# A change to a kernel

A Trainium2 kernel in raw Bass. Each change is traced through the code before it is run; then its result is given, and at the end why.

## The inputs

From the reference program:

~~~python
kernel_name = 'mk_hybrid_d1_jaxref_r8_e5d653'
~~~

The reference program's inputs, by name, type and shape:

~~~text
L0_attn_a_x: float32 [4, 1024, 128]
L0_attn_a_qkv_w: float32 [384, 128]
L0_attn_a_qkv_b: float32 [384]
L0_attn_a_out_w: float32 [128, 128]
L0_attn_a_out_b: float32 [128]
L0_attn_b_Wq_down: float32 [128, 1024]
L0_attn_b_Wk_down: float32 [128, 1024]
L0_attn_b_Wv_down: float32 [128, 1024]
L0_attn_b_Wq_up_c: float32 [64, 4]
L0_attn_b_Wq_up_e: float32 [64, 4]
L0_attn_b_Wk_up_c: float32 [64, 4]
L0_attn_b_Wk_up_e: float32 [64, 4]
L0_attn_b_Wv_up: float32 [64, 8]
L0_attn_b_Wc: float32 [128, 128]
L0_ffn_W_exp: float32 [128, 512]
L0_ffn_b_exp: float32 [512]
L0_ffn_up_weights: float32 [9, 256, 2, 2]
L0_ffn_up_bias: float32 [512]
L0_ffn_down_weights: float32 [9, 256, 2, 2]
L0_ffn_W_con: float32 [512, 128]
L0_ffn_b_con: float32 [128]
L0_ffn_down_bias: float32 [128]
~~~

## The kernel

This version passes the check below. Parts that the changes do not touch are left out, as marked.

~~~python
from contextlib import ExitStack
import numpy as np
import concourse.bass as bass
from concourse import mybir
P = 128
B = 4
T = 1024
D = 128
H = 16
DH = D // H
HG = 4
G = H // HG
KT = T // P
CH = 512
CT = CH // P
NC = T // CH
HID = 512
HC = HID // P
STAGES = 9
LAT = 64
VW = DH + 1
SPLIT = 3
R_SPLIT = SPLIT * SPLIT * DH
R_BIAS = 3 * KT
R_MAX = R_SPLIT + R_BIAS
R_ALL = R_MAX + SPLIT
LEAD = 16
ROWS_LAG = 6
SIDES = 3
EPS = 1e-5
SCALE = float(np.float32(1.0) / np.sqrt(np.float32(DH)))
BIG = 1e30
F32 = mybir.dt.float32
BF16 = mybir.dt.bfloat16
ALU = mybir.AluOpType
ACT = mybir.ActivationFunctionType
AX_X = mybir.AxisListType.X
def attention_plan(causal):
    steps, pieces = [], []
    for qc in range(NC):
        for kb in range(KT):
            lo = max(0, kb * P - qc * CH) if causal else 0
            if lo < CH:
                steps.append((qc, kb, lo))
    for h in range(HG):
        for qt in range(KT):
            for half in range(NC):
                width = min(CH, (qt + 1) * P - half * CH) if causal else CH
                if width > 0:
                    at = qt * P - half * CH
                    pieces.append((h, qt, half, width, at if 0 <= at < width else None))
    return steps, pieces
def build(nc, x, out, wqkv, bqk, bv, wout_a, bout, ident, identb, alibi_q, alibi_k, dist, mask,
          down_t, up, sign, cos, sin, wout_b, w_exp, b_exp, up_w, up_bias, down_w, w_con_t, b_con,
          down_bias):
    ctx = ExitStack()
    with ctx:
        def sb(name, shape, dt=F32):
            return ctx.enter_context(nc.sbuf_tensor(name, shape, dt))
        def sem(name):
            return ctx.enter_context(nc.semaphore(name))
        def sems(name, n):
            return [sem(f"{name}{i}") for i in range(n)]
        def dram(name, shape, dt):
            return nc.dram_tensor(name, shape, dt, kind="Internal").ap()
        X = sb("X", [P, B * KT, D])
        O = sb("O", [P, B * KT, D])
        V = sb("V", [P, B, KT, H * VW])
        QA = sb("QA", [R_ALL, G, HG, T], BF16)
        KA = sb("KA", [R_ALL, G, HG, T], BF16)
        VR = sb("VR", [P, G, KT, HG * VW])
        DIST = sb("DIST", [P, H, P], BF16)
        MASK = sb("MASK", [P, 2, P], BF16)
        IDB = sb("IDB", [P, P], BF16)
        ID = sb("ID", [P, P])
        MX = sb("MX", [P, 2, HG * KT, NC])
        NM = sb("NM", [P, 3, HG * KT])
        MP = sb("MP", [P, 2, SPLIT, HG * KT], BF16)
        MT = sb("MT", [SPLIT * HG * KT, G, P], BF16)
        OT = sb("OT", [P, NC, CH])
        RD = sb("RD", [P, 2, CT * HG])
        WQKV = sb("WQKV", [P, 3, D])
        BQK = sb("BQK", [P, 2])
        BV = sb("BV", [P, D])
        WOUT = sb("WOUT", [P, 2, D])
        BOUT = sb("BOUT", [P, D])
        WB = sb("WB", [P, 5, D])
        UP = sb("UP", [P, 5, DH])
        SIGN = sb("SIGN", [P, DH])
        BD = sb("BD", [P, 5, 2, DH])
        COS = sb("COS", [P, T])
        SIN = sb("SIN", [P, T])
        WUP = sb("WUP", [P, HID])
        BUP = sb("BUP", [P, HC])
        UPB = sb("UPB", [P, HC])
        WDNT = sb("WDNT", [P, HID])
        WDN = sb("WDN", [P, HC, D])
        BEFF = sb("BEFF", [1, HID])
        FB = sb("FB", [P, 2, D])
        HALF = sb("HALF", [P, CT])
        CHAIN = 10 * CH
        WORK = sb("WORK", [P, 2 * CHAIN])
        ROT = WDNT
        SPL = sb("SPL", [P, 2, 2, SPLIT, CH], BF16)
        STATS = sb("STATS", [P, 2, CT, 6])
        MV = sb("MV", [P, 2, CT, 2])
        VE = sb("VE", [P, 2, CT])
        RS = sb("RS", [P, 2, CT])
        def work(j, at, n=1):
            return WORK[:, j * CHAIN + at * CH:j * CHAIN + (at + n) * CH]
        xn = [work(j, 0) for j in range(2)]
        xt = [work(j, 1) for j in range(2)]
        os_ = [work(j, 2) for j in range(2)]
        ott = [work(j, 3) for j in range(2)]
        gel = [work(j, 4, HC) for j in range(2)]
        q32 = [(work(j, 8), os_[j]) for j in range(2)]
        rest = [(work(j, 9), ott[j]) for j in range(2)]
        PR = WORK[:, 0:4 * 2 * CH].rearrange("p (s h q) -> p s h q", s=4, h=2)
        DOWN = O[:, 0:3 * 8, :].rearrange("p (k j) c -> p k j c", k=3)
        at = 8 * CH
        WST = WORK[:, at:at + 4 * CH].rearrange("p (b w) -> p b w", b=2)
        TMP = WORK[:, at + 4 * CH:at + 6 * CH].rearrange("p (b w) -> p b w", b=4)
        YW = WORK[:, at + 6 * CH:at + 8 * CH].rearrange("p (b w) -> p b w", b=2)
        YB = WORK[:, at + 8 * CH:at + 10 * CH].rearrange("p (b w) -> p b w", b=2)
        YC = WORK[:, at + 10 * CH:at + 12 * CH].rearrange("p (b w) -> p b w", b=2)
        PS = ctx.enter_context(nc.psum_tensor("PS", [P, 8, CH], F32))
        SM_BANK, OT_BANK = 4, 7
        qs = [dram(f"qs{i}", [B, SPLIT, DH, H, T], BF16) for i in range(2)]
        ks = [dram(f"ks{i}", [B, SPLIT, DH, H, T], BF16) for i in range(2)]
        x_in = sem("x_in")
        consts_in = sem("consts_in")
        bias_rows_in = sem("bias_rows_in")
        phase = sem("phase")
        setup = sem("setup")
        apart = sem("apart")
        fold = sem("fold")
        folded_pe = sem("folded_pe")
        bfly_in = sems("bfly_in", 2)
        bfly = sem("bfly")
        out_sem = sem("out_sem")
        block = ctx.enter_context(nc.Block())
        ENGINES = 5
        X_LOADS = B + 4
        def wait_apart(e, s, value):
            e.wait_ge(s, value)
            e.sem_inc(apart, 1)
        def end_phase(e, n):
            e.drain().then_inc(phase, 1)
            e.wait_ge(phase, ENGINES * n)
        class Chunks:
            def __init__(self, name, layer, attended, ffn, project):
                self.layer, self.attended, self.ffn, self.project = layer, attended, ffn, project
                self.norms = 2 if ffn and project is not None else 1
                self.turns = self.norms + attended
                self.first_wide = HC if ffn else 0
                self.projections = (0 if project is None else (2 if project == 0 else 4))
                self.wides = self.first_wide + self.projections
                self.split = 3 if project == 0 else 4
                self.lag = 2 if ffn else 1
                self.last_xt = [gel[j][:, 0:CH] if ffn else xt[j] for j in range(2)]
                def two(signal, used=True):
                    return sems(f"{name}_{signal}", 2) if used else None
                self.o_copied = two("o_copied", attended)
                self.x_biased = two("x_biased", attended and layer == 0)
                self.ffn_biased = two("ffn_biased", ffn)
                self.x_added = two("x_added", attended)
                self.stats_done = two("stats_done")
                self.mv_done = two("mv_done")
                self.var_ready = two("var_ready")
                self.rstd_ready = two("rstd_ready")
                self.xn_ready = two("xn_ready")
                self.turn_full = two("turn_full")
                self.turn_free = two("turn_free")
                self.y_full = two("y_full", attended)
                self.y_used = two("y_used", attended)
                self.d_full = two("d_full", ffn)
                self.d_used = two("d_used", ffn)
                self.v_full = two("v_full", project is not None)
                self.v_used = two("v_used", project is not None)
                self.wide_full = two("wide_full")
                self.gelu_done = two("gelu_done", ffn)
                self.proj_used = two("proj_used", project is not None)
                self.split_step = two("split_step", project is not None)
                self.parts_done = two("parts_done", project is not None)
                self.stored = two("stored", project is not None)
        CA = Chunks("pa", 0, 0, 0, 0)
        CB = Chunks("pb", 0, 1, 1, 1)
        CC = Chunks("pc", 1, 1, 1, None)
        def slots(e, c, slot):
            def at(it, k, lag):
                if isinstance(it, int):
                    n = NC * it + k - lag
                    return divmod(n, NC) if 0 <= n < NC * B else None
                back, j = divmod(k - lag, NC)
                return (it + back if back else it), j
            def batch(it):
                for k in range(NC):
                    where = (at(it, k, 0), at(it, k, 1) if c.ffn else None,
                             at(it, k, c.lag) if c.project is not None else None)
                    if any(w is not None for w in where):
                        slot(*where)
            batch(0)
            with e.Fori(1, B) as it:
                batch(it)
            batch(B)
        def bank(j, i):
            return PS[:, 4 * j + i, :]
        def tile0(it, j):
            return it * KT + j * CT
        def blocks(it, j, n=CT, first=0):
            at = tile0(it, j) + first
            return slice(at, at + n) if isinstance(it, int) else bass.ds(at, n)
        def block_of(it):
            return slice(it, it + 1) if isinstance(it, int) else bass.ds(it, 1)
        def chunks_pe(pe, c):
            def turn(it, j, i, src):
                pe.wait_ge(c.turn_free[j], it * c.turns + (i + 1))
                for t in range(CT):
                    mm = pe.transpose(bank(j, 0)[:, t * P:(t + 1) * P], src[:, t * P:(t + 1) * P], ID[:, :])
                mm.then_inc(c.turn_full[j], 1)
            def normed(it, j, k):
                pe.wait_ge(c.xn_ready[j], it * c.norms + (k + 1))
                turn(it, j, c.attended + k, xn[j])
            def wide(it, j, n, lhs, rhs):
                m, own = (n - 2, 1) if n >= 2 else (n - 2 + c.wides, 0)
                if m < c.first_wide:
                    pe.wait_ge(c.gelu_done[j], it * HC + (own * HC + m + 1))
                else:
                    pe.wait_ge(c.proj_used[j], it * c.projections
                               + (own * c.projections + m - c.first_wide + 1))
                pe.matmul(bank(j, 2 + n % 2), lhs, rhs, start=True, stop=True).then_inc(c.wide_full[j], 1)
            def rows(it, j, src, weights, full):
                for t in range(CT):
                    mm = pe.matmul(bank(j, 1)[:, t * P:(t + 1) * P], src[:, t * P:(t + 1) * P], weights,
                                   start=True, stop=True)
                mm.then_inc(full[j], 1)
            weights, VALUES = (WQKV, 2) if c.project == 0 else (WB, 4)
            def do(part, step, *more):
                if part:
                    step(*part, *more)
            def attended(it, j):
                pe.wait_ge(c.o_copied[j], it + 1)
                turn(it, j, 0, os_[j])
            def out_projection(it, j):
                pe.wait_ge(c.turn_free[j], it * c.turns + 2)
                pe.wait_ge(c.d_used[j], it + 1)
                rows(it, j, ott[j], WOUT[:, c.layer, :], c.y_full)
            def expand(it, j, n):
                if n == 0:
                    pe.wait_ge(c.turn_free[j], it * c.turns + (c.attended + 2))
                wide(it, j, n, WUP[:, n * P:(n + 1) * P], xt[j])
            def contract(it, j, tiles):
                if tiles[0] == 0:
                    if c.v_used is not None:
                        pe.wait_ge(c.v_used[j], it + 1)
                    pe.wait_ge(c.y_used[j], it + 2)
                    pe.wait_ge(c.gelu_done[j], it * HC + 2 * HC)
                for t in tiles:
                    for n in range(HC):
                        mm = pe.matmul(bank(j, 1)[:, t * P:(t + 1) * P],
                                       gel[j][:, n * CH + t * P:n * CH + (t + 1) * P],
                                       WDN[:, n, :], start=(n == 0), stop=(n == HC - 1))
                if tiles[-1] == CT - 1:
                    mm.then_inc(c.d_full[j], 1)
            def project(it, j, k):
                if k == 0:
                    pe.wait_ge(c.turn_free[j], it * c.turns + (c.turns + 1))
                wide(it, j, c.first_wide + k, weights[:, k, :], c.last_xt[j])
            def values(it, j):
                pe.wait_ge(c.v_used[j], it + 1)
                if c.ffn:
                    pe.wait_ge(c.d_used[j], it + 2)
                    if isinstance(it, int) and it == B - 1:
                        pe.wait_ge(c.y_used[j], it + 2)
                    else:
                        pe.wait_ge(c.y_used[j], it + 3)
                rows(it, j, c.last_xt[j], weights[:, VALUES, :], c.v_full)
            def slot(first, second, third):
                if c.project == 0:
                    do(third, project, 0)
                    do(third, project, 1)
                    do(third, values)
                    do(first, normed, 0)
                elif c.project == 1:
                    do(second, expand, 0)
                    do(second, expand, 1)
                    do(second, expand, 2)
                    do(third, normed, 1)
                    do(second, expand, 3)
                    do(first, attended)
                    do(third, project, 0)
                    do(first, out_projection)
                    do(third, project, 1)
                    do(second, contract, range(CT))
                    do(third, project, 2)
                    do(third, project, 3)
                    do(first, normed, 0)
                    do(third, values)
                else:
                    do(second, expand, 0)
                    do(first, attended)
                    do(second, expand, 1)
                    do(second, expand, 2)
                    do(first, out_projection)
                    do(second, expand, 3)
                    do(second, contract, range(CT - 1))
                    do(first, normed, 0)
                    do(second, contract, range(CT - 1, CT))
            for j in range(2):
                for s in (c.y_full, c.d_full, c.v_full):
                    if s is not None:
                        pe.sem_inc(s[j], 1)
            slots(pe, c, slot)
        def chunks_act(act, c):
            def turn(it, j, i, dst, readers):
                act.wait_ge(c.turn_full[j], it * c.turns + (i + 1))
                if readers is not None:
                    act.wait_ge(readers[j], it + 1)
                if c.ffn and c.project is not None and i == 0 and (not isinstance(it, int) or it):
                    act.wait_ge(c.stored[j], it * 32 - 31)
                nc.scalar.copy(dst, bank(j, 0)).then_inc(c.turn_free[j], 1)
            def gelu(it, j, n):
                act.wait_ge(c.wide_full[j], it * c.wides + (n + 1))
                if n == 0:
                    act.wait_ge(c.d_full[j], it + 1)
                    if c.v_full is not None:
                        act.wait_ge(c.v_full[j], it + 1)
                nc.scalar.activation(gel[j][:, n * CH:(n + 1) * CH], bank(j, 2 + n % 2), ACT.Gelu,
                                     bias=BUP[:, n:n + 1]).then_inc(c.gelu_done[j], 1)
            def values(it, j):
                act.wait_ge(c.v_full[j], it + 2)
                nc.scalar.copy(values_of(it, j), bank(j, 1).rearrange("p (t h d) -> p t h d", t=CT, h=H))\
                    .then_inc(c.v_used[j], 1)
            def slot(first, second, third):
                if c.project == 0:
                    if first:
                        turn(*first, 0, xt[first[1]], c.v_full)
                    return
                if second:
                    gelu(*second, 0)
                    if c.project == 1:
                        gelu(*second, 1)
                        gelu(*second, 2)
                if third:
                    turn(*third, 2, c.last_xt[third[1]], None)
                if second and c.project == 1:
                    gelu(*second, 3)
                if first:
                    turn(*first, 0, ott[first[1]], c.y_full)
                if second and c.project is None:
                    for n in range(1, HC):
                        gelu(*second, n)
                if first:
                    turn(*first, 1, xt[first[1]], None)
                if third:
                    values(*third)
            for j in range(2):
                act.sem_inc(c.turn_free[j], 1)
                if c.ffn:
                    act.sem_inc(c.gelu_done[j], HC)
            slots(act, c, slot)
        def values_of(it, j):
            return V[:, block_of(it), j * CT:(j + 1) * CT, :]\
                .rearrange("p a t (h w) -> p (a t) h w", h=H)[:, :, :, 0:DH]
        def chunks_pool(pool, c):
            def power(it, j, k):
                pool.wait_ge(c.var_ready[j], it * c.norms + (k + 1))
                nc.gpsimd.tensor_tensor(RS[:, j, :], VE[:, j, :], HALF[:, :], ALU.pow).then_inc(c.rstd_ready[j], 1)
            def bias(it, j, row, sem_):
                xs = X[:, blocks(it, j), :]
                nc.gpsimd.tensor_tensor(xs, xs, row.unsqueeze(1).broadcast_to([P, CT, D]),
                                        ALU.add).then_inc(sem_[j], 1)
            def last_part(it, j, qk):
                pool.wait_ge(c.split_step[j], it * 2 * c.split + (qk + 1) * c.split)
                nc.gpsimd.tensor_tensor(SPL[:, j, qk, 2, :], rest[j][qk], SPL[:, j, qk, 1, :],
                                        ALU.subtract).then_inc(c.parts_done[j], 1)
            def slot(first, second, third):
                if first and c.attended:
                    it, j = first
                    if not isinstance(it, int) or it:
                        wait_apart(pool, c.turn_free[j], it * c.turns - (c.turns - 2))
                        if c.project is not None:
                            wait_apart(pool, c.stored[j], it * 32 - 31)
                    nc.gpsimd.tensor_copy(os_[j].rearrange("p (t d) -> p t d", t=CT),
                                          O[:, blocks(it, j), :]).then_inc(c.o_copied[j], 1)
                    if c.layer == 0:
                        bias(it, j, BOUT[:, :], c.x_biased)
                if first:
                    power(*first, 0)
                if third:
                    last_part(*third, 0)
                if first and c.ffn:
                    it, j = first
                    wait_apart(pool, c.xn_ready[j], it * c.norms + 1)
                    bias(it, j, FB[:, 0, :], c.ffn_biased)
                if second and c.norms == 2:
                    power(*second, 1)
                if third:
                    last_part(*third, 1)
            slots(pool, c, slot)
        def chunks_dve(dve, c):
            adds = c.attended + c.ffn
            def add(it, j, k, full, used, biased):
                dve.wait_ge(full[j], it + 2)
                if biased is not None:
                    dve.wait_ge(biased[j], it + 1)
                xs = X[:, blocks(it, j), :]
                nc.vector.tensor_tensor(xs, bank(j, 1).rearrange("p (t d) -> p t d", t=CT), xs,
                                        ALU.add).then_inc(c.x_added[j], 1)
                dve.wait_ge(c.x_added[j], it * adds + (k + 1))
                dve.sem_inc(used[j], 1)
            def row_of(it, j, t):
                return X[:, blocks(it, j, 1, t), :].rearrange("p a d -> p (a d)")
            def stats(it, j, k):
                for t in range(CT):
                    s = nc.vector.bn_stats(STATS[:, j, t, :], row_of(it, j, t))
                s.then_inc(c.stats_done[j], 1)
                wait_apart(dve, c.stats_done[j], it * c.norms + (k + 1))
                for t in range(CT):
                    s = nc.vector.bn_aggr(MV[:, j, t, :], STATS[:, j, t, :])
                s.then_inc(c.mv_done[j], 1)
                dve.wait_ge(c.mv_done[j], it * c.norms + (k + 1))
                nc.vector.tensor_scalar(VE[:, j, :], MV[:, j, :, 1], EPS, None, ALU.add).then_inc(c.var_ready[j], 1)
            def norm(it, j, k):
                dve.wait_ge(c.rstd_ready[j], it * c.norms + (k + 1))
                dve.wait_ge(c.turn_free[j], it * c.turns + (c.attended + k + 1 if k else 1))
                for t in range(CT):
                    s = nc.vector.tensor_scalar(xn[j][:, t * P:(t + 1) * P], row_of(it, j, t),
                                                MV[:, j, t, 0:1], RS[:, j, t:t + 1], ALU.subtract, ALU.mult)
                s.then_inc(c.xn_ready[j], 1)
            def project(it, j, qk):
                scale = SCALE if qk == 0 else 1.0
                q, r = q32[j][qk], rest[j][qk]
                if qk == 0:
                    dve.wait_ge(c.stored[j], it * 32 + 1)
                if c.project == 0:
                    n = c.first_wide + qk
                    dve.wait_ge(c.wide_full[j], it * c.wides + (n + 1))
                    nc.vector.tensor_scalar(q, bank(j, 2 + n % 2), BQK[:, qk:qk + 1], scale,
                                            ALU.add, ALU.mult).then_inc(c.proj_used[j], 1)
                else:
                    cols = slice(j * CH, (j + 1) * CH)
                    for i, (dst, table) in enumerate(((r, COS), (ROT[:, :], SIN))):
                        n = c.first_wide + 2 * qk + i
                        dve.wait_ge(c.wide_full[j], it * c.wides + (n + 1))
                        nc.vector.scalar_tensor_tensor(out=dst, in0=bank(j, 2 + n % 2), scalar=scale,
                                                       in1=table[:, cols], op0=ALU.mult,
                                                       op1=ALU.mult).then_inc(c.proj_used[j], 1)
                    dve.wait_ge(c.proj_used[j], it * c.projections + (c.projections + 2 * qk + 2))
                    nc.vector.tensor_tensor(q, r, ROT[:, :], ALU.add).then_inc(c.split_step[j], 1)
            def split(it, j, qk):
                q, r, step = q32[j][qk], rest[j][qk], it * 2 * c.split + (qk + 1) * c.split
                if c.project == 0:
                    dve.wait_ge(c.proj_used[j], it * c.projections + (c.projections + qk + 1))
                else:
                    dve.wait_ge(c.split_step[j], step - 3)
                nc.vector.tensor_copy(SPL[:, j, qk, 0, :], q).then_inc(c.split_step[j], 1)
                dve.wait_ge(c.split_step[j], step - 2)
                nc.vector.tensor_tensor(r, q, SPL[:, j, qk, 0, :], ALU.subtract).then_inc(c.split_step[j], 1)
                dve.wait_ge(c.split_step[j], step - 1)
                nc.vector.tensor_copy(SPL[:, j, qk, 1, :], r).then_inc(c.split_step[j], 1)
            def values(it, j):
                dve.wait_ge(c.v_full[j], it + 2)
                nc.vector.tensor_tensor(values_of(it, j), bank(j, 1).rearrange("p (t h d) -> p t h d", t=CT, h=H),
                                        BV[:, :].rearrange("p (h d) -> p h d", h=H).unsqueeze(1)
                                        .broadcast_to([P, CT, H, DH]), ALU.add).then_inc(c.v_used[j], 1)
            def slot(first, second, third):
                if third:
                    project(*third, 0)
                if first:
                    if c.attended:
                        add(*first, 0, c.y_full, c.y_used, c.x_biased if c.layer == 0 else None)
                    stats(*first, 0)
                if third:
                    split(*third, 0)
                if first:
                    norm(*first, 0)
                if second:
                    add(*second, 1, c.d_full, c.d_used, c.ffn_biased)
                    if c.norms == 2:
                        stats(*second, 1)
                if third:
                    project(*third, 1)
                if second and c.norms == 2:
                    norm(*second, 1)
                if third:
                    split(*third, 1)
                    if c.project == 0:
                        values(*third)
            for j in range(2):
                for s in (c.y_used, c.d_used, c.v_used):
                    if s is not None:
                        dve.sem_inc(s[j], 1)
                if c.project is not None:
                    dve.sem_inc(c.proj_used[j], c.projections)
            slots(dve, c, slot)
        def chunks_sp(sp, c):
            def slot(first, second, third):
                if c.project is None and second:
                    it, j = second
                    sp.wait_ge(c.x_added[j], it * 2 + 2)
                    sp.dma_start(out[block_of(it), j * CH:(j + 1) * CH, :]
                                 .rearrange("a (t p) d -> p (a t) d", p=P),
                                 X[:, blocks(it, j), :]).then_inc(out_sem, 16)
                if third:
                    it, j = third
                    for qk, scratch in enumerate((qs[c.project], ks[c.project])):
                        sp.wait_ge(c.parts_done[j], it * 2 + (qk + 1))
                        sp.dma_start(scratch[block_of(it), :, :, :, j * CH:(j + 1) * CH]
                                     .rearrange("a s d h t -> (d h) (a s) t"),
                                     SPL[:, j, qk, :, :]).then_inc(c.stored[j], 16)
            if c.project is not None:
                for j in range(2):
                    sp.sem_inc(c.stored[j], 1)
            slots(sp, c, slot)
            for j in range(2):
                if c.project is not None:
                    sp.wait_ge(c.stored[j], 32 * B + 1)
            if c.project is None:
                sp.wait_ge(out_sem, 16 * NC * B)
        class Attention:
            def __init__(self, layer):
                self.layer = layer
                self.steps, self.pieces = attention_plan(layer == 1)
                self.ns = len(self.steps)
                self.quota = self.shares()
                n = "ab"[layer]
                self.loaded = sems(f"{n}_loaded", G)
                self.maxed = sems(f"{n}_maxed", G)
                self.values = sem(f"{n}_values")
                self.st_full = sem(f"{n}_st_full")
                self.exp_done = sem(f"{n}_exp_done")
                self.pv_done = sem(f"{n}_pv_done")
                self.ot_free = sem(f"{n}_ot_free")
                self.ot_turned = sem(f"{n}_ot_turned")
                self.sm_full = sem(f"{n}_sm_full")
                self.sm_free = sem(f"{n}_sm_free")
# ... lines 538 to 543 left out
                self.total = len(self.steady)
                self.final = [y for y in self.steady if y[2][0] == "out" or y[2][1] < G]
                steady = [k % SIDES for k in range(self.total)]
                before = steady[-self.base:]
# ... lines 548 to 550 left out
            def distances(self, history, slots):
                whole = history + slots
                result = []
                for k in range(len(history), len(whole)):
                    d = next((d for d in range(1, k + 1) if whole[k - d] == whole[k]), None)
                    result.append((whole[k], d))
                return result
            def shares(self):
                n = len(self.pieces)
                cost = [self.pieces[(i + LEAD) % n][3] + 64 for i in range(n)]
                weight = [(CH - lo) * 2 + (256 if 0 <= kb * P - qc * CH < CH else 0) + 64
                          for qc, kb, lo in self.steps]
                quota, i, spent, done = [], 0, 0, 0
                for w in weight:
                    done += w
                    first = i
                    while i < n and spent + cost[i] / 2 < sum(cost) * done / sum(weight):
                        spent += cost[i]
                        i += 1
# ... lines 570 to 572 left out
            def items(self, g, s):
# ... lines 574 to 576 left out
                for p in range(first, first + self.quota[s]):
                    items.append(("piece", p // n + 1, p % n))
                    if p % n == ROWS_LAG - 1:
                        items.append(("rows", p // n))
                half = next(i for i, (qc, _, _) in enumerate(self.steps) if qc == 1)
                if s == half + 3:
                    items.append(("out", g, 0))
                if g and s == 2:
                    items.append(("out", g - 1, 1))
                if g == G - 1 and s == self.ns - 1:
                    items.append(("out", g, 1))
                return items
            def side(self, it, last, g, s):
                items, slots = (self.final, self.slots_final) if last else (self.steady, self.slots_steady)
                return [(it * self.total + (self.base + k), slots[k][0], slots[k][1], x)
                        for k, (gg, ss, x) in enumerate(items) if (gg, ss) == (g, s)]
        AA, AB = Attention(0), Attention(1)
        def batches(e, body):
            with e.Fori(0, B - 1) as it:
                body(it, False)
            body(B - 1, True)
        def unit_of(it, g):
            return (it, g) if g < G else (it + 1, g - G)
        def attention_pe(pe, a):
            ns = a.ns
            def scores(it, g, s, pair, m):
                b, g = unit_of(it, g)
                qc, kb, lo = a.steps[s]
                if s == 0 and pair == 0:
                    pe.wait_ge(a.maxed[g], (b + 1) * 48)
                if m is not None:
                    pe.wait_ge(a.exp_done, m)
                for hh in range(2):
# ... lines 610 to 612 left out
                    mm = pe.matmul(PS[:, 2 * pair + hh, lo:CH], KA[:, g, h, kb * P:(kb + 1) * P],
                                   QA[:, g, h, qc * CH + lo:(qc + 1) * CH], start=True, stop=not has)
                    if has:
                        block = DIST[:, g * HG + h, :] if a.layer == 0 else MASK[:, 0, :]
# ... lines 617 to 619 left out
            def weighted(it, g, s):
                qc, kb, lo = a.steps[s]
                t = it * (G * ns) + (g * ns + s)
                if s == 0:
# ... lines 624 to 626 left out
                pe.wait_ge(a.exp_done, t * 2 + 2)
                last = s + 1 == ns or a.steps[s + 1][0] != qc
                for h in range(HG):
                    mm = pe.matmul(PS[32 * h:32 * h + VW, OT_BANK, lo:CH],
# ... lines 631 to 634 left out
            def side(n, slot, back, item, it=0):
                kind = item[0]
                if back is not None:
                    pe.wait_ge(a.sm_free, n - (back - 1))
                bank_ = PS[:, SM_BANK + slot, :]
                if kind == "piece":
# ... lines 641 to 644 left out
                    mm = pe.matmul(bank_[:, 0:width], QA[0:R_MAX, g, h, qt * P:(qt + 1) * P],
                                   KA[0:R_MAX, g, h, half * CH:half * CH + width],
                                   start=True, stop=diagonal is None)
                    if diagonal is not None:
                        block = DIST[:, g * HG + h, :] if a.layer == 0 else MASK[:, 1, :]
                        mm = pe.matmul(bank_[:, diagonal:diagonal + P], IDB[:, :], block, start=False, stop=True)
# ... lines 651 to 654 left out
                else:
                    o = NC * item[1] + item[2]
                    pe.wait_ge(a.ot_free, it * (G * NC) + (o + 2))
                    for t in range(CT):
                        mm = pe.transpose(bank_[:, t * P:(t + 1) * P], OT[:, item[2], t * P:(t + 1) * P], ID[:, :])
                mm.then_inc(a.sm_full, 1)
# ... lines 661 to 665 left out
            def body(it, last):
                for g in range(G):
                    for s in range(ns):
# ... lines 669 to 672 left out
                        for pair in range(2):
                            if not (last and following[0] == G):
                                scores(it, following[0], following[1], pair, t * 2 + (pair + 1))
                            for x in todo[cuts[pair]:cuts[pair + 1]]:
# ... lines 677 to 681 left out
        def attention_act(act, a):
            ns = a.ns
            def exps(it, g, s, pair, first=False):
                lo = a.steps[s][2]
                t = it * (G * ns) + (g * ns + s)
                act.wait_ge(a.st_full, t * 2 + (pair + 1))
                if not first:
                    act.wait_ge(a.pv_done, t)
                nc.scalar.activation(PR[:, 2 * ((g * ns + s) % 2) + pair, :, lo:CH],
                                     PS[:, 2 * pair:2 * pair + 2, lo:CH], ACT.Exp).then_inc(a.exp_done, 1)
# ... lines 692 to 694 left out
            def body(it, last):
                for g in range(G):
                    for s in range(ns):
                        qc = a.steps[s][0]
                        for pair in range(2):
                            f = (g, s + 1) if s + 1 < ns else (g + 1, 0)
                            if not (last and f[0] == G):
                                exps(it, f[0], f[1], pair)
                        if s + 1 == ns or a.steps[s + 1][0] != qc:
                            t = it * (G * ns) + (g * ns + s)
                            act.wait_ge(a.pv_done, t + 2)
                            act.wait_ge(a.ot_turned, it * (G * NC) + (NC * g + qc + 1))
                            nc.scalar.copy(OT[:, qc, :], PS[:, OT_BANK, :]).then_inc(a.ot_free, 1)
            batches(act, body)
        def attention_dve(dve, a):
            RCHAIN = 5
# ... lines 711 to 723 left out
            def side(it, n, slot, item):
# ... lines 725 to 739 left out
                else:
                    g, qc = item[1], item[2]
                    o = NC * g + qc
                    rows = bank_.rearrange("p (t h r) -> p t h r", t=CT, h=HG)
                    rd = RD[:, qc, :].rearrange("p (t h) -> p t h", t=CT)
                    nc.vector.reciprocal(rd, rows[:, :, :, DH]).then_inc(a.ot_turned, 1)
                    dve.wait_ge(a.ot_turned, it * (G * NC) + (o + 3))
                    dst = O[:, bass.ds(it * KT + qc * CT, CT), g * HG * DH:(g + 1) * HG * DH]
                    nc.vector.tensor_tensor(dst.rearrange("p t (h d) -> p t h d", h=HG), rows[:, :, :, 0:DH],
                                            rd.unsqueeze(3).broadcast_to([P, CT, HG, DH]),
                                            ALU.mult).then_inc(a.sm_free, 1)
            dve.sem_inc(a.ot_turned, 2)
            for n, item in enumerate(a.before):
                side(0, n, a.slots_before[n][0], item)
            def body(it, last):
                for g in range(G):
                    for s in range(ns):
                        for n, slot, _, item in a.side(it, last, g, s):
                            side(it, n, slot, item)
            ns = a.ns
            batches(dve, body)
        def attention_pool(pool, a, extra):
            def values(b, g):
                nc.gpsimd.tensor_copy(VR[:, g, :, :].unsqueeze(1),
                                      V[:, bass.ds(b, 1), :, g * HG * VW:(g + 1) * HG * VW]).then_inc(a.values, 1)
            for g in range(G):
                values(0, g)
            extra(pool)
            with pool.Fori(0, B - 1) as it:
                for g in range(G):
                    wait_apart(pool, a.pv_done, it * (G * a.ns) + ((g + 1) * a.ns + 1))
                    values(it + 1, g)
        def attention_sp(sp, a):
            def load(b, g):
                heads = slice(g * HG, (g + 1) * HG)
                for i in range(SPLIT):
                    for j in range(SPLIT):
                        r = (SPLIT * i + j) * DH
                        sp.dma_start(QA[r:r + DH, g, :, :].rearrange("d h t -> d (h t)"),
                                     qs[a.layer][bass.ds(b, 1), i, :, heads, :].rearrange("a d h t -> (a d) (h t)"))\
                            .then_inc(a.loaded[g], 16)
                    r = SPLIT * i * DH
                    sp.dma_start(KA[r:r + SPLIT * DH, g, :, :].rearrange("d h t -> d (h t)"),
                                 ks[a.layer][bass.ds(b, 1), :, :, heads, :].rearrange("a s d h t -> (a s d) (h t)"))\
                        .then_inc(a.loaded[g], 16)
            def maxima(g, n):
                sp.wait_ge(a.sm_free, n + 1)
                for i in range(SPLIT):
                    sp.dma_start(QA[R_MAX + i:R_MAX + i + 1, g, :, :].rearrange("a h (q t) -> a (h q) t", t=P),
                                 MT[i * HG * KT:(i + 1) * HG * KT, g, :]).then_inc(a.maxed[g], 16)
# ... lines 790 to 792 left out
            def body(it, last):
                for g in range(G):
                    for s in range(a.ns):
                        for n, _, _, item in a.side(it, last, g, s):
                            if item[0] == "rows":
                                maxima(item[1] % G, n)
                    if not last:
                        sp.wait_ge(a.exp_done, it * (2 * G * a.ns) + 2 * (g + 1) * a.ns)
                        load(it + 1, g)
            batches(sp, body)
        def butterflies(pool):
            done = [0]
            def settle():
                pool.wait_ge(bfly, done[0])
            def op(dst, a, b, f):
                nc.gpsimd.tensor_tensor(dst, a, b, f).then_inc(bfly, 1)
                done[0] += 1
            def stage(stage, tensors, w, crossed):
# ... lines 811 to 824 left out
            def load(n):
                src = up_w[n:n + 1, :] if n < STAGES else down_w[2 * STAGES - 1 - n:2 * STAGES - n, :]
                pool.dma_start(WST[:, n % 2, :], src.broadcast_to([P, 4 * HID // 2])).then_inc(bfly_in[n % 2], 16)
# ... lines 828 to 843 left out
        def _(sp):
# ... lines 845 to 874 left out
            chunks_sp(sp, CC)
        @block.gpsimd
        def _(pool):
            nc.gpsimd.memset(HALF[:, :], -0.5).then_inc(fold, 1)
            nc.gpsimd.memset(V[:, :, :, :].rearrange("p b k (h w) -> p (b k h) w", w=VW)[:, :, DH:VW], 1.0)
            nc.gpsimd.memset(MX[:, :, :, :], -3.0e38)
            nc.gpsimd.memset(BD[:, :, :, :], 0.0).then_inc(fold, 1)
            pool.wait_ge(fold, 2)
            chunks_pool(pool, CA)
            end_phase(pool, 1)
            def extra(pool):
                nc.gpsimd.tensor_tensor(FB[:, 0, :], FB[:, 0, :], FB[:, 1, :], ALU.add)
                pool.dma_start(YW[:, 0, :], w_exp).then_inc(consts_in, 16)
                pool.dma_start(YB[0:1, 0, :], b_exp).then_inc(consts_in, 16)
                pool.dma_start(YC[:, 0, :], w_con_t).then_inc(consts_in, 16)
                pool.wait_ge(consts_in, 48)
                butterflies(pool)
            attention_pool(pool, AA, extra)
            end_phase(pool, 2)
            nc.gpsimd.memset(MX[:, :, :, :], -3.0e38)
            end_phase(pool, 3)
            chunks_pool(pool, CB)
# ... lines 897 to 901 left out
        def _(act):
            chunks_act(act, CA)
            act.wait_ge(folded_pe, 1)
            nc.scalar.copy(WB[:, 0:4, :], PS[:, 0, :].rearrange("p (k d) -> p k d", k=4))
            nc.scalar.copy(WB[:, 4, :], PS[:, 1, 0:P])
            end_phase(act, 1)
            attention_act(act, AA)
            end_phase(act, 2)
            act.wait_ge(folded_pe, 2)
            nc.scalar.copy(WDN[:, :, :], PS[:, 0, :].rearrange("p (n d) -> p n d", n=HC))
            end_phase(act, 3)
            chunks_act(act, CB)
# ... lines 914 to 943 left out
        def _(pe):
            pe.wait_ge(x_in, 16 * X_LOADS)
            chunks_pe(pe, CA)
            pe.wait_ge(CA.turn_free[0], B * CA.turns + 1)
            pe.wait_ge(CA.v_used[0], B + 1)
            pe.wait_ge(fold, 4)
# ... lines 950 to 987 left out
def _rope():
    dim = DH // 2
    inv = (np.float32(1.0) / np.float32(10000.0) ** (np.arange(0, dim, 2, dtype=np.float32) / np.float32(dim)))
    freqs = np.arange(T, dtype=np.float32)[:, None] * inv.astype(np.float32)[None, :]
    emb = np.concatenate([freqs, freqs], -1).T
    cos = np.ones((DH, T), np.float32)
    sin = np.zeros((DH, T), np.float32)
    cos[DH // 2:] = np.cos(emb)
    sin[DH // 2:] = np.sin(emb)
    return np.repeat(cos, H, 0), np.repeat(sin, H, 0)
def kernel(**inputs):
# ... lines 999 to 1010 left out
    def down(name):
        return a[name].T.reshape(D // (2 * DH), P, D).transpose(1, 0, 2)
    def up(c, e):
        return np.concatenate([a[c], a[e]], 1)
    swap = [1, 0, 3, 2]
    q_up, k_up = up("attn_b_Wq_up_c", "attn_b_Wq_up_e"), up("attn_b_Wk_up_c", "attn_b_Wk_up_e")
    def swapped(u):
        return np.concatenate([u[:, :4], u[:, 4:][:, swap]], 1)
# ... lines 1019 to 1034 left out
    args = {k[3:]: nc.dram_tensor(k, v.shape, mybir.dt.from_np(v.dtype), kind="ExternalInput").ap()
            for k, v in arrays.items()}
    out = nc.dram_tensor("out", (B, T, D), F32, kind="ExternalOutput").ap()
# ... lines 1038 to 1041 left out
~~~

## The check

Each version is built for the chip and then run in the instruction-level simulator with its race detector on. The run must end, and the outputs must be finite and agree with the reference within bounds. A version can fail by a data race, a semaphore race, a deadlock, NaN or inf, wrong values, a read of memory that it has not written, or a refusal by the build. The simulator fills memory that was never written with NaN and refuses most reads of bytes that still belong to an earlier tile.

## Change 1, to the kernel above

~~~diff
--- before.py
+++ after.py
@@ -155,7 +155,8 @@
                 self.first_wide = HC if ffn else 0
                 self.projections = (0 if project is None else (2 if project == 0 else 4))
                 self.wides = self.first_wide + self.projections
-                self.split = 3 if project == 0 else 4
+                self.sums = 2 if project == 1 else 0
+                self.steps = self.sums + 2 * 2 + 2
                 self.lag = 2 if ffn else 1
                 self.last_xt = [gel[j][:, 0:CH] if ffn else xt[j] for j in range(2)]
                 def two(signal, used=True):
@@ -331,7 +332,16 @@
                 act.wait_ge(c.v_full[j], it + 2)
                 nc.scalar.copy(values_of(it, j), bank(j, 1).rearrange("p (t h d) -> p t h d", t=CT, h=H))\
                     .then_inc(c.v_used[j], 1)
+            def gather(it, j):
+                if not isinstance(it, int) or it:
+                    act.wait_ge(c.turn_free[j], it * c.turns - (c.turns - 2))
+                    if c.project is not None:
+                        act.wait_ge(c.stored[j], it * 32 - 31)
+                nc.scalar.copy(os_[j].rearrange("p (t d) -> p t d", t=CT),
+                               O[:, blocks(it, j), :]).then_inc(c.o_copied[j], 1)
             def slot(first, second, third):
+                if first and c.attended:
+                    gather(*first)
                 if c.project == 0:
                     if first:
                         turn(*first, 0, xt[first[1]], c.v_full)
@@ -371,18 +381,12 @@
                 nc.gpsimd.tensor_tensor(xs, xs, row.unsqueeze(1).broadcast_to([P, CT, D]),
                                         ALU.add).then_inc(sem_[j], 1)
             def last_part(it, j, qk):
-                pool.wait_ge(c.split_step[j], it * 2 * c.split + (qk + 1) * c.split)
+                pool.wait_ge(c.split_step[j], it * c.steps + (c.sums + 3 * (qk + 1)))
                 nc.gpsimd.tensor_tensor(SPL[:, j, qk, 2, :], rest[j][qk], SPL[:, j, qk, 1, :],
                                         ALU.subtract).then_inc(c.parts_done[j], 1)
             def slot(first, second, third):
                 if first and c.attended:
                     it, j = first
-                    if not isinstance(it, int) or it:
-                        wait_apart(pool, c.turn_free[j], it * c.turns - (c.turns - 2))
-                        if c.project is not None:
-                            wait_apart(pool, c.stored[j], it * 32 - 31)
-                    nc.gpsimd.tensor_copy(os_[j].rearrange("p (t d) -> p t d", t=CT),
-                                          O[:, blocks(it, j), :]).then_inc(c.o_copied[j], 1)
                     if c.layer == 0:
                         bias(it, j, BOUT[:, :], c.x_biased)
                 if first:
@@ -442,6 +446,8 @@
                     cols = slice(j * CH, (j + 1) * CH)
                     for i, (dst, table) in enumerate(((r, COS), (ROT[:, :], SIN))):
                         n = c.first_wide + 2 * qk + i
+                        if qk == 1 and i == 1:
+                            dve.wait_ge(c.split_step[j], it * c.steps + 1)
                         dve.wait_ge(c.wide_full[j], it * c.wides + (n + 1))
                         nc.vector.scalar_tensor_tensor(out=dst, in0=bank(j, 2 + n % 2), scalar=scale,
                                                        in1=table[:, cols], op0=ALU.mult,
@@ -449,15 +455,16 @@
                     dve.wait_ge(c.proj_used[j], it * c.projections + (c.projections + 2 * qk + 2))
                     nc.vector.tensor_tensor(q, r, ROT[:, :], ALU.add).then_inc(c.split_step[j], 1)
             def split(it, j, qk):
-                q, r, step = q32[j][qk], rest[j][qk], it * 2 * c.split + (qk + 1) * c.split
+                q, r = q32[j][qk], rest[j][qk]
+                step = it * c.steps + (c.sums + 3 * qk)
                 if c.project == 0:
                     dve.wait_ge(c.proj_used[j], it * c.projections + (c.projections + qk + 1))
                 else:
-                    dve.wait_ge(c.split_step[j], step - 3)
+                    dve.wait_ge(c.split_step[j], it * c.steps + (qk + 1))
                 nc.vector.tensor_copy(SPL[:, j, qk, 0, :], q).then_inc(c.split_step[j], 1)
-                dve.wait_ge(c.split_step[j], step - 2)
+                dve.wait_ge(c.split_step[j], step + 1)
                 nc.vector.tensor_tensor(r, q, SPL[:, j, qk, 0, :], ALU.subtract).then_inc(c.split_step[j], 1)
-                dve.wait_ge(c.split_step[j], step - 1)
+                dve.wait_ge(c.split_step[j], step + 2)
                 nc.vector.tensor_copy(SPL[:, j, qk, 1, :], r).then_inc(c.split_step[j], 1)
             def values(it, j):
                 dve.wait_ge(c.v_full[j], it + 2)
@@ -465,14 +472,12 @@
                                         BV[:, :].rearrange("p (h d) -> p h d", h=H).unsqueeze(1)
                                         .broadcast_to([P, CT, H, DH]), ALU.add).then_inc(c.v_used[j], 1)
             def slot(first, second, third):
-                if third:
-                    project(*third, 0)
                 if first:
                     if c.attended:
                         add(*first, 0, c.y_full, c.y_used, c.x_biased if c.layer == 0 else None)
                     stats(*first, 0)
                 if third:
-                    split(*third, 0)
+                    project(*third, 0)
                 if first:
                     norm(*first, 0)
                 if second:
@@ -481,6 +486,7 @@
                         stats(*second, 1)
                 if third:
                     project(*third, 1)
+                    split(*third, 0)
                 if second and c.norms == 2:
                     norm(*second, 1)
                 if third:
~~~

### Trace

1. Hunks, in order.
- `Chunks.__init__`: `split` is replaced by `sums` and `steps`, which are counts for `split_step`.
- `chunks_act`: a new `gather` reads O, writes `os_[j]`, waits on `turn_free` and `stored`, and increments `o_copied`. It opens each slot of an attended pass that has a `first`.
- `chunks_pool`: `last_part` gets a new target. The copy O→`os_` and its two `wait_apart` calls go.
- DVE `project`: a wait on `split_step` is added before the second write of ROT.
- DVE `split`: new wait targets.
- DVE `slot`: `project(third,0)` moves behind `stats(first)`, and `split(third,0)` moves behind `project(third,1)`.

2. Counts in CA. `project == 0` gives `sums = 0` and `steps = 6`. `split(0)` at it=0 makes 1, 2, 3, with waits `step + 1` = 1 and `step + 2` = 2. `split(1)` has step 3, makes 4, 5, 6, and waits 4 and 5. Pool waits 3 and then 6. At it=3 the base is 18 and the last count is 24. In `split`, `proj_used` is waited at it*2+3 and it*2+4. It begins at 2, and both increments come from the DVE in queue order. The counts agree.

3. Counts in CB. `sums = 2`, `steps = 8`. At it=0, `project(0)` makes 1 and `project(1)` makes 2. `split(0)` waits 1, makes 3, waits 3 (step=2), makes 4, waits 4, makes 5. Pool's `last_part(0)` waits 0+2+3 = 5. `split(1)` waits 2, makes 6, waits step+1 = 6 (step=5), makes 7, waits 7, makes 8. Pool waits 8. At it=1 the base is 8, and at it=3 it is 24 with the last count 32. No printed line still uses `c.split`.

4. ROT is one buffer for both qk and both j. Can `project(1)` overwrite it while the sum of qk 0 reads it? The old order had `split(0)` and its waits between. The new line `dve.wait_ge(c.split_step[j], it * c.steps + 1)` stands before the SIN write and needs the sum of qk 0 to be complete. For the next slot, with the other j, the reader is the sum of qk 1. `split(1)` has already waited for `it * c.steps + (qk + 1)` = base+2, so that read is over. Closed on both sides.

5. Same-engine read after write on the DVE. The Trainium skill's VectorE page says its DRAIN does not make that safe without a semaphore.
- In CB, the sum reads r and ROT after `proj_used` at it*4+4+2*qk+2, as before.
- `split(0)` copies q after base+1, and `split(1)` after base+2.
- The subtract reads SPL part 0 after step+1. The copy of r follows step+2.
- The subtract overwrites `rest[j][0]`, whose earlier reader is the sum counted by base+1.
- In CA the copies wait on `proj_used`.
Every such pair has its wait.

6. `os_[j]` is also `q32[j][1]`, and `ott[j]` is `rest[j][1]`. CB has lag 2, so one slot holds first=(it,j) and third=(it-1,j). `gather(it)` may write only when third (it-2) has been stored. It waits `it * 32 - 31`: at it=1 that is 1 (SP's initial increment), at it=2 it is 33 (both stores of batch 0), at it=3 it is 65. These are full counts of both DMAs. Those stores follow pool's last parts, which follow the DVE reads of `os_`.
The PE's read of the old `os_` is covered by `turn_free[j] >= 3*it-1`: at it=1 that is 2, the initial 1 plus turn 0 of batch 0.

7. In the other direction, `project(third,1)` writes `os_[j]` in the slot where the PE transposes the gathered data. Still ahead of it on the DVE is `add(*first, 0, c.y_full, ...)`, waiting `full[j] >= it + 2`. `y_full` comes from `out_projection`, which the PE issues after `attended` and which reads `ott` itself. Matmuls complete in program order, so both PE reads are over. In `batch(B)` first is None, and those reads were closed by the add of batch 3.

8. CC: turns = 2, so `gather` waits `turn_free[j] >= 2*it`. At it=1 that is 2, the initial 1 plus turn 0 of batch 0. There is no projection, so nothing else takes `os_`. CA has `attended` 0, so `gather` never runs there.

9. Is the new ACT operand legal, and who wrote it? `nc.scalar.copy` is fp32 SBUF to SBUF, [P, 4, 128] on both sides, with a register offset on the block dimension of O. ACT may read and write SBUF. O is written by the DVE in the attention, and the printed `end_phase` (drain plus a wait for all five engines) separates AA from CB. The lines between CB, AB and CC are partly left out; the gather keeps its place inside the pass. The move changes the engine, not the phase.

10. What did pool lose with the two waits? Its next operation is the BOUT bias on X blocks (it,j). In CB, the earlier accesses to those blocks belong to CA, behind the phases, and the DVE add waits `x_biased >= it+1`. `power` needs `var_ready`; `last_part` writes SPL only after `split_step`, itself behind the DVE's `stored` wait in `project(0)`. Neither relied on the removed waits. `apart` is never waited on in the printed lines.

11. Could ACT block at the head of its slot? At slot (2,0) it wants `stored[0] >= 33`, produced by third (0,0) in slot (1,0). That chain needs ACT only up to `gelu`, both turns and the preceding slots, all issued before. Its own `turn_free` target is also older. No wait points forward.

12. Could the DVE reorder form a cycle? Slot (2,0) of CB: first=(2,0), second=(1,1), third=(1,0).
- DVE `add(first)` needs `out_projection`. PE precedes it with expands, `normed(third,1)`, `attended` and project 0. Project 0 is wide n=4 and waits only on gelu 2. `d_used[0] >= 3` comes from the previous slots.
- PE project 1 is n=5 and waits gelu 3. DVE `project(0)` can then run.
- PE `contract(second)` waits on `y_used[1]`, `v_used[1]` and gelu, none produced by a later DVE item of this slot.
- PE projects 2 and 3 wait for `proj_used` from DVE `project(0)`, which precedes DVE `project(1)`.
No cycle.

13. Pool blocks in `last_part(third,0)` until `split(0)`, now late. Does the DVE need pool meanwhile? `norm(first)` needs `power(first,0)`, issued by pool before `last_part`. `add(second)` needs `ffn_biased[1]` of batch 1, from pool's previous slot. `norm(second,1)` needs `power(second,1)`, behind `last_part(third,0)`, but `split(*third, 0)` comes before `norm(*second, 1)` on the DVE. Pool is released in time. In CA pool's `power(first,0)` also stands before `last_part`.

14. PSUM banks. Bank (j,2) and (j,3) are rewritten by projects 2 and 3 only after `proj_used`, and by the next expand after the earlier projections. Delayed DVE reads merely delay these. Bank (j,1) passes from out-projection to values through `y_used[j] >= it+3`, or +2 at the last batch. ACT reads only after `v_full`. No unordered pair arises.

15. Weighing. No fault was met. The riskiest new access is ACT's write of `os_[j]`, shared with the key projection. `act.wait_ge(c.stored[j], it * 32 - 31)` closes it on one side, and the DVE add's `y_full` wait on the other. The second ROT write is closed by the added `split_step` wait. The counts agree for first, middle and last batches, so the forecast is that the version passes.

Verdict before the run: it passes the check (chance of passing: 92 in 100).

### Result

The version passed the check.

## Why change 1 passed

A near version failed with a data race:

~~~text
RaceCondition: Single-core race (core 0)
READ(SPL) without proper synchronization with prior op WRITE(SPL) which is DVE instruction #1438, but this READ is only synchronized with DVE instructions through #1437.
Prior Instruction I-6381 : DVE TensorCopy wait:S[pb_split_step0]>=R[DVE_tmp_6378] out=[dt.bfloat16@SPL_set:[[6144, 128], [1, 512]]] in=[dt.float32@WORK_set+4096:[[10240, 128], [1, 512]]]  update:S[pb_split_step0]++1
[cut]
~~~

From that version to this one (the hunks that bear on the fault; one other is left out):

~~~diff
--- before.py
+++ after.py
@@ -156,5 +156,6 @@
                 self.projections = (0 if project is None else (2 if project == 0 else 4))
                 self.wides = self.first_wide + self.projections
-                self.split = 3 if project == 0 else 4
+                self.sums = 2 if project == 1 else 0
+                self.steps = self.sums + 2 * 2 + 2
                 self.lag = 2 if ffn else 1
                 self.last_xt = [gel[j][:, 0:CH] if ffn else xt[j] for j in range(2)]
@@ -381,5 +382,5 @@
                                         ALU.add).then_inc(sem_[j], 1)
             def last_part(it, j, qk):
-                pool.wait_ge(c.split_step[j], it * 2 * c.split + (qk + 1) * c.split)
+                pool.wait_ge(c.split_step[j], it * c.steps + (c.sums + 3 * (qk + 1)))
                 nc.gpsimd.tensor_tensor(SPL[:, j, qk, 2, :], rest[j][qk], SPL[:, j, qk, 1, :],
                                         ALU.subtract).then_inc(c.parts_done[j], 1)
@@ -453,13 +456,14 @@
                     nc.vector.tensor_tensor(q, r, ROT[:, :], ALU.add).then_inc(c.split_step[j], 1)
             def split(it, j, qk):
-                q, r, step = q32[j][qk], rest[j][qk], it * 2 * c.split + (qk + 1) * c.split
+                q, r = q32[j][qk], rest[j][qk]
+                step = it * c.steps + (c.sums + 3 * qk)
                 if c.project == 0:
                     dve.wait_ge(c.proj_used[j], it * c.projections + (c.projections + qk + 1))
                 else:
-                    dve.wait_ge(c.split_step[j], step - 3)
+                    dve.wait_ge(c.split_step[j], it * c.steps + (qk + 1))
                 nc.vector.tensor_copy(SPL[:, j, qk, 0, :], q).then_inc(c.split_step[j], 1)
-                dve.wait_ge(c.split_step[j], step - 2)
+                dve.wait_ge(c.split_step[j], step + 1)
                 nc.vector.tensor_tensor(r, q, SPL[:, j, qk, 0, :], ALU.subtract).then_inc(c.split_step[j], 1)
-                dve.wait_ge(c.split_step[j], step - 1)
+                dve.wait_ge(c.split_step[j], step + 2)
                 nc.vector.tensor_copy(SPL[:, j, qk, 1, :], r).then_inc(c.split_step[j], 1)
             def values(it, j):
~~~

The easiest place to break was the meaning of `split_step` in pass pb. After the reorder both sums are issued before the first split, so per batch the counts are: sums 1 and 2, first split 3, 4, 5, second split 6, 7, 8.

The version before the last diff keeps `step = it * 2 * c.split + (qk + 1) * c.split` with `split` = 4. For qk 0 in batch 0 its wait before the subtract is `step - 2` = 2. The second sum already meets that, while the TensorCopy into SPL raises the count only to 3. The message names that copy: it waits on `pb_split_step0`, writes SPL at offset 0 and reads WORK+4096, which is `work(0, 8)`, so j 0, qk 0. The unprinted reader is likely the subtract.

Change 1 waits `step + 1` = 3 with `step` = `c.sums + 3 * qk` = 2, then 4 before the second copy. Pool waits 5 instead of 4, and 4 is only the subtract. For qk 1 the old targets 6, 7 and 8 equal the new ones.

The rule comes from the code's counts and the message: a wait must exceed every count reachable without the producer. The Trainium skill's VectorE page adds that the DRAIN does not make a same-engine read after write safe.

On a chip. No chip run of this version is shown, and a pass in the simulator leaves that open.

The trace in hindsight. The forecast was right. Step 3 decided it: it recounted 1, 2, then 3, 4, 5 and 6, 7, 8, and matched the waits 3, 4, 6, 7 and Pool's 5 and 8. Step 5 tied the DVE reads of r, ROT, q and SPL to their waits.

Step 12 is false where it says project 0 "waits only on gelu 2". With k 0 it also runs `pe.wait_ge(c.turn_free[j], it * c.turns + (c.turns + 1))`, which is 7 at it = 1. ACT supplies it by turn 2 of the third item, fed by `normed(third, 1)`, which PE issues earlier. So the conclusion of no cycle stands.

The result settles the doubts about `os_` sharing and deadlock for the simulator only. Step 9 left the phase lines between CB and CC unseen.

To carry over. When operations that increment one shared counting semaphore are reordered, recount every wait on it, on each engine, and check that its target cannot be reached before the wanted producer has finished.
